# A change to a kernel

A Trainium2 kernel in raw Bass for eight cores. Each change is traced through the code before it is run; then its result is given, and at the end why.

## The inputs

From the reference program:

~~~python
kernel_name = 'mk_decoder_preln_d1_seqx_r2_6950f6'
~~~

The reference program's inputs, by name, type and shape, before any split over the cores:

~~~text
x: float32 [16, 100, 512]
ctx_1024: float32 [16, 722, 512]
L0_attn_qkv_w: float32 [1536, 512]
L0_attn_qkv_b: float32 [1536]
L0_attn_out_w: float32 [512, 512]
L0_attn_out_b: float32 [512]
L0_attn_decay_alpha: float32 [16]
L0_xattn_W_qkv: float32 [512, 1536]
L0_xattn_W_proj: float32 [512, 512]
L0_xattn_b_proj: float32 [512]
L0_ffn_router_w: float32 [16, 512]
L0_ffn_router_b: float32 [16]
L0_ffn_expert_w: float32 [16, 512, 512]
~~~

## The kernel

This version passes the check below. Parts that the changes do not touch are left out, as marked.

~~~python
from contextlib import ExitStack
import concourse.bass as bass
from concourse import mybir
F32 = mybir.dt.float32
F16 = mybir.dt.float16
ALU = mybir.AluOpType
ACT = mybir.ActivationFunctionType
AX = mybir.AxisListType
P = 128
NCORES = 8
B, T, D = 16, 100, 512
LB = B // NCORES
NTK = LB * T
S = 722
H, HD = 16, 32
E = 16
KD = D // P
HB = P // HD
# ... lines 19 to 26 left out
WS = 64.0
SCALE = float(HD) ** -0.5
LN_EPS = 1e-5
EPS = 1e-10
BIG = 3.0e38
PR = 4
PV_LAG = PR - 1
# ... lines 34 to 44 stand in the diff
    return sum(n for _, _, n in PIECES[:piece + 1])
def chunks_of(piece):
    return range(chunks_to(piece) - PIECES[piece][2], chunks_to(piece))
NH = 7
STEPS = [(u, c) for u in range(NU) for c in range(NC)]
# ... lines 50 to 70 stand in the diff
    for _k, _unit in enumerate(_units):
        for _part in range(_parts):
            FILL_AT.setdefault(POINTS[_i + _k * _parts + _part], []).append((_unit, _part, _parts))
for _point, _units in (
        ("tail1", [("E", 4)]), ("tail2", [("X", 1)]), ("tail3", [("E", 5)]), ("tail4", [("T", 1), ("E", 6)]),
        ("tail5", [("R", 1)]), ("tail6", [("G", 1), ("I", 1)])):
# ... lines 77 to 83 left out
FILL = [unit for units in FILL_AT.values() for unit, part, _ in units if part == 0]
FILL_NO = {unit: i for i, unit in enumerate(FILL)}
# ... lines 86 to 93 left out
FULL = list(range(NH, E))
EBANKS = (0, 4, 6, 2)
def decoder_layer(nc, x_in, ctx_in, qkv_w, out_w, xqkv_w, xproj_w, router_w, expert_w, qk_bias, row_bias, decay,
                  ident_in, dist_in, ones_in, y_out):
    gate_dram = nc.dram_tensor("gate_scratch", [LB, E, T], F32, kind="Internal").ap()
    with ExitStack() as stack:
# ... lines 100 to 103 left out
        def at(name, shape, dt):
            n = mybir.dt.size(dt)
            for s in shape[1:]:
                n *= s
            t = nc.alloc_sbuf_tensor_at(name, shape, dt, offset=cursor[0])
            cursor[0] += -(-n // 32) * 32
            assert cursor[0] <= base + room, (name, cursor[0] - base - room)
            return t
# ... lines 112 to 115 left out
        def sem(name):
            return stack.enter_context(nc.semaphore(name))
        ident = at("ident", [P, P], F32)
        rows = at("rows", [T, 3 * D + E], F32)
        vb_row, ob_row, pb_row = (rows[:, i * D:(i + 1) * D] for i in range(3))
        rb_row = rows[:, 3 * D:3 * D + E]
        decay_row = at("decay_row", [T, H], F32)
        qkb_col = at("qkb_col", [P, 2 * KD], F32)
        X = at("X", [T, LB, D], F32)
        xn = ring("xn", LB, [T, D], F32)
        x2e = xn
        nT_hi, nT_lo = pair("nT", [P, KD, NTK])
        attT_hi, attT_lo = pair("attT", [P, KD, NTK])
        qx_hi, qx_lo = pair("qx", [P, KD, NTK])
        router_raw = at("router_raw", [P, KD, E], F32)
        rT_hi, rT_lo = pair("rT", [P, KD, E])
        eps_col = at("eps_col", [P, 1], F32)
        stats, mv = at("stats", [T, LB, 6], F32), at("mv", [T, LB, 2], F32)
# ... lines 134 to 140 stand in the diff
        lg, rep = (at(n, [T, LB, E + 2], F32) for n in ("lg", "rep"))
        top8 = at("top8", [T, LB, 8], F32)
        mask, ex, gate = (at(n, [T, LB, E], F32) for n in ("mask", "ex", "gate"))
        gsum = at("gsum", [T, LB, 8], F32)
        gateT = ring("gateT", LB, [E, T], F32)
        raw = ring("raw", NRAW, [P, KD * D], F32)
        wop_hi, wop_lo = pair("wop", [P, KD, D])
        ew = [None] * ESLOTS
        first = cursor[0]
        wqkv_hi, wqkv_lo = pair("wqkv", [P, 3, KD, D])
# ... lines 151 to 162 left out
        for i, old in enumerate(("wx0", "ctx0", "wx1", "VA0", "wx2")):
            first = cursor[0]
# ... lines 165 to 176 left out
        first = cursor[0]
# ... lines 178 to 184 left out
        first = cursor[0]
# ... lines 186 to 197 left out
        qT, kT = at("qT", [P, KD, NTK], F32), at("kT", [P, KD, NTK], F32)
        probs = ring("probs", LB, [T, HB, KD * T], F32)
        pT = ring("pT", LB, [T, HB, KD * T], F32)
        decay_bias = at("decay_bias", [T, HB, KD * T], F32)
        V1 = ring("V1", LB, [T, D], F32)
        neg_dist = at("neg_dist", [T, T], F32)
# ... lines 204 to 217 stand in the diff
                self.bn, self.var, self.log, self.rec, self.shift, self.xn, self.tr, self.hi, self.lo, self.bias = (
                    sem(f"ln{n}_{s}") for s in ("bn", "var", "log", "rec", "shift", "xn", "tr", "hi", "lo", "bias"))
        ln1, ln2, ln3 = Norm(1), Norm(2), Norm(3)
        ln1_xn1, k_ev, vb_ld = sem("ln1_xn1"), sem("k_ev"), sem("vb_ld")
        qk_mm, qk_ev, v_mm, v_ev = sem("qk_mm"), sem("qk_ev"), sem("v_mm"), sem("v_ev")
        s1_mm, s1_t, s1_max, s1_sub, s1_exp, s1_sum, s1_rec, s1_nrm = (
            sem(f"s1_{n}") for n in ("mm", "t", "max", "sub", "exp", "sum", "rec", "nrm"))
        pT_tr, pT_ev, o1_mm, o1_hi, o1_lo = sem("pT_tr"), sem("pT_ev"), sem("o1_mm"), sem("o1_hi"), sem("o1_lo")
        out_mm, res1, q_mm, q_hi, q_lo = sem("out_mm"), sem("res1"), sem("q_mm"), sem("q_hi"), sem("q_lo")
        fill_mm, fill_hi, fill_free, plain_ev = sem("fill_mm"), sem("fill_hi"), sem("fill_free"), sem("plain_ev")
        ones_ld, qs_ld = sem("ones_ld"), sem("qs_ld")
        ks_ld = [sem(f"ks_ld{p}") for p in range(NU // 2)]
        max_mm, max_rd, max_tr, max_ev = sem("max_mm"), sem("max_rd"), sem("max_tr"), sem("max_ev")
        st_mm, p_exp, p_los, pv_mm = sem("st_mm"), sem("p_exp"), sem("p_los"), sem("pv_mm")
        nrm, att_rd, at_tr, at_hi, at_lo = sem("nrm"), sem("att_rd"), sem("at_tr"), sem("at_hi"), sem("at_lo")
        lg_set, top_dve, lg_exp, x2e_set = (sem(n) for n in ("lg_set", "top_dve", "lg_exp", "x2e_set"))
        gate_out, gate_ld = sem("gate_out"), [[sem(f"gate_ld{b}_{part}") for part in range(2)] for b in range(LB)]
        half_mm, half_mul, plain_mul = sem("half_mm"), sem("half_mul"), sem("plain_mul")
        e_mm, e_mul, e_add, y_st = sem("e_mm"), sem("e_mul"), sem("e_add"), sem("y_st")
        STACK_DMAS = 3
        TOP_STEPS = 16
        def need(eng, s, v):
            if v > 0:
                eng.wait_ge(s, v)
        def filled(eng, unit):
            if unit[0] == "E":
                eng.wait_ge(plain_ev, unit[1] + 1)
            else:
                eng.wait_ge(fill_free, LATER.index(unit) + 1)
        def is_split(eng, piece, kd=None):
# ... lines 248 to 269 left out
        def raw_of(piece):
            n = PIECES[piece][2]
            w = S if n < KD else D
            return raw[piece % NRAW][:, 0:n * w].rearrange("p (k n) -> p k n", k=n)
# ... lines 274 to 309 left out
        def bank(i, n=P, cols=512):
            return psum[0:n, i, 0:cols]
# ... lines 312 to 315 left out
        def fill_bank(unit):
            return FILL_NO[unit] % 2
# ... lines 318 to 320 left out
        ATTEND_BANK, OUT_BANK, LN2_BANK, Q_BANKS, WARM_UP_BANK = 2, 6, 4, (2, 3, 4, 5), 7
# ... lines 322 to 325 left out
        def _(sp):
            def load(piece):
                if piece >= NRAW:
                    is_split(sp, piece - NRAW)
                name, k, n = PIECES[piece]
# ... lines 331 to 344 stand in the diff
            sp.dma_start(qkb_col[:], qk_bias).then_inc(qkb_ld, 16)
            load(2)
            sp.dma_start(vb_row, row_bias[:, 0:D]).then_inc(vb_ld, 16)
            for piece in range(3, PIECE["xqkv", 2] + 1):
                load(piece)
            sp.dma_start(rows[:, D:], row_bias[:, D:]).then_inc(rows_ld, 16)
            sp.dma_start(router_raw[:], router_w).then_inc(router_ld, 16)
            for piece in range(PIECE["wo", 0], PIECE["ctx1", 1] + 1):
                load(piece)
            def stack_queries():
                for r, part in enumerate((qx_hi, qx_lo, qx_hi)):
                    sp.dma_start(QS[HD * r:HD * r + HD, :, :, :], part[:]).then_inc(qs_ld, 16)
            def stack_keys(p):
                filled(sp, ("K", 2 * p + 1, 1))
                if p >= 2:
                    sp.wait_ge(st_mm, (2 * p - 2) * NC)
                two = slice(2 * p % 4, 2 * p % 4 + 2)
                for r, part in enumerate((k_hi, k_hi, k_lo)):
                    sp.dma_start(KS[p % 2][HD * r:HD * r + HD, :, :, :], part[:, two, :]).then_inc(ks_ld[p], 16)
            sp.wait_ge(o1_mm, LB)
            for p in range(2):
                sp.dma_start(KS[p][SROWS:SROWS + 1, :, :, :], ones_in).then_inc(ones_ld, 16)
# ... lines 367 to 401 left out
        def _(pool):
# ... lines 403 to 411 left out
            def add_bias(st, b, bias):
                normalisation(pool, st, b)
                pool.tensor_tensor(X[:, b, :], X[:, b, :], bias, ALU.add).then_inc(st.bias, 1)
# ... lines 415 to 418 left out
            def subtract_max(m):
                pool.wait_ge(s1_max, m + 1)
                with_heads(m, sm_max, ALU.add).then_inc(s1_sub, 1)
            def scale_probs(m):
                pool.wait_ge(s1_rec, m + 1)
                with_heads(m, sm_sum, ALU.mult).then_inc(s1_nrm, 1)
            def split(chunk):
                piece, kd = CHUNKS[chunk]
                if chunk not in ON_POOL:
                    return
                if first_of_engine(chunk):
                    split_place_free(pool, piece)
                pool.wait_ge(split_hi, chunk + 1)
                hi, lo = split_of(piece)
                pool.tensor_tensor(lo[:, kd, :], raw_of(piece)[:, kd, :], hi[:, kd, :],
                                   ALU.subtract).then_inc(split_lo_pool, 1)
            for k in range(2):
                for chunk in chunks_of(PIECE["ctx0", k]):
                    split(chunk)
# ... lines 438 to 451 stand in the diff
            pool.wait_ge(o1_mm, LB)
            pool.memset(VA[1][:, :, :, HD:HD + 1], 1.0).then_inc(pad_set, 1)
            for r in range(PR):
                pool.memset(P_hi[r][:, HB * T:], 0.0).then_inc(pad_set, 1)
                pool.memset(P_lo[r][:, HB * T:], 0.0).then_inc(pad_set, 1)
            for b in range(LB):
                add_bias(ln2, b, pb_row)
            def add_parts(u):
                pool.wait_ge(nrm, 3 * u + 3)
                need(pool, at_tr, u - 1)
                pool.tensor_tensor(att2[u % 2][:], av_hi[:], av_lo[:], ALU.add).then_inc(att_rd, 1)
# ... lines 463 to 474 left out
            def add_expert(i, cols):
# ... lines 476 to 478 left out
                pool.tensor_tensor(a, a, t, ALU.add).then_inc(e_add, 1)
            pool.wait_ge(gate_ld[0][0], 16)
            filled(pool, ("I", 0))
            for e in range(NH):
# ... lines 483 to 485 left out
                pool.tensor_tensor(t, t, g, ALU.mult).then_inc(plain_mul, 1)
                pool.wait_ge(plain_mul, e + 1)
                need(pool, e_add, e)
                pool.tensor_tensor(acc[:, :, tokens(0)], acc[:, :, tokens(0)], t, ALU.add).then_inc(e_add, 1)
# ... lines 490 to 493 left out
            for e in FULL[:-1]:
                pool.wait_ge(e_mul, e - NH + 1)
                add_expert(add_no(e), slice(0, NTK))
        @block.scalar
# ... lines 498 to 506 stand in the diff
                last = act.activation(split_of(piece)[0][:, kd, :], raw_of(piece)[:, kd, :], ACT.Copy,
                                      scale=weight_scale(piece))
                last.then_inc(split_hi, 1)
            def split_piece(name, k=0):
                for chunk in chunks_of(PIECE[name, k]):
                    split(chunk)
            def inverse_std(st, b):
                act.wait_ge(st.var, b + 1)
                act.activation(log_var[:, b:b + 1], mv[:, b, 1:2], ACT.Ln, bias=eps_col[0:T, 0:1]).then_inc(st.log, 1)
                act.wait_ge(st.log, b + 1)
                act.activation(rstd[:, b:b + 1], log_var[:, b:b + 1], ACT.Exp, scale=-0.5).then_inc(st.rec, 1)
            def normalised(st, b):
                act.wait_ge(st.shift, b + 1)
                act.activation(xn[b][:], X[:, b, :], ACT.Identity, bias=shift[:, b:b + 1],
                               scale=rstd[:, b:b + 1]).then_inc(st.xn, 1)
            def turned_hi(st, b, bk):
                act.wait_ge(st.tr, b + 1)
# ... lines 524 to 555 stand in the diff
                act.wait_ge(s1_sub, m + 1)
                act.activation(pr, pr, ACT.Exp).then_inc(s1_exp, 1)
            def turned_probs(m):
                b, hf = m // 2, m % 2
                for j2 in range(2):
                    act.wait_ge(pT_tr, 2 * m + j2 + 1)
                    act.activation(pT[b][:, 2 * hf + j2, :], bank(turn_bank(m, j2), T, KD * T),
                                   ACT.Copy).then_inc(pT_ev, 1)
            def attended_hi(b):
                act.wait_ge(o1_mm, b + 1)
                act.activation(attT_hi[:, :, tokens(b)], blocks(ATTEND_BANK + b, width=T), ACT.Copy).then_inc(o1_hi, 1)
            def evacuate(point):
                for unit in EVACUATE_AT.get(point, []):
                    i, bk = FILL_NO[unit], fill_bank(unit)
                    if unit[0] not in "KVTE":
                        continue
                    act.wait_ge(fill_mm, i + 1)
                    if unit[0] == "E":
                        e = unit[1]
                        need(act, e_add, e - len(plain) + 1)
                        act.wait_ge(st_mm, (NU - 2) * NC)
                        act.activation(plain[e % len(plain)][:], blocks(bk, width=T), ACT.Copy).then_inc(plain_ev, 1)
                        continue
                    if unit[0] == "K":
                        _, u, hf = unit
                        if u >= 4:
                            act.wait_ge(ks_ld[u // 2 - 2], 16 * STACK_DMAS)
                        act.activation(k_hi[:, u % 4, SH * hf:SH * hf + SH], bank(bk, P, SH), ACT.Copy,
                                       scale=1.0 / WS).then_inc(fill_hi, 1)
                    elif unit[0] == "V":
                        _, b, c = unit
                        if c == 0:
                            act.wait_ge(pad_set, 1 if b == 0 else 2)
                        act.activation(VA[b][0:CS[c], c, :, 0:HD], blocks(bk, CS[c], H, HD), ACT.Copy,
                                       scale=1.0 / WS).then_inc(fill_hi, 1)
# ... lines 591 to 630 stand in the diff
                act.activation(QS[SROWS:SROWS + 1, :, f, tokens(b)],
                               psum[SROWS:SROWS + 1, 2, 0:HB * T].rearrange("o (j t) -> o j t", j=HB),
                               ACT.Copy).then_inc(max_ev, 1)
            def attended_again_hi(u):
                b, f = u // KD, u % KD
                act.wait_ge(at_tr, u + 1)
                act.activation(attT_hi[:, f, tokens(b)], psum[:, 6 + u % 2, 300:300 + T], ACT.Copy).then_inc(at_hi, 1)
# ... lines 638 to 643 left out
            for n in range(NSTEP):
# ... lines 645 to 651 left out
                act.activation(P32[r][0:m, :], bank(4 + n % 2, m, HB * T), ACT.Exp, scale=SCALE).then_inc(p_exp, 1)
# ... lines 653 to 673 left out
        def _(dve):
            def split(chunk):
                piece, kd = CHUNKS[chunk]
                if chunk in ON_POOL:
                    return
                if first_of_engine(chunk):
                    split_place_free(dve, piece)
                dve.wait_ge(split_hi, chunk + 1)
                hi, lo = split_of(piece)
                dve.scalar_tensor_tensor(out=lo[:, kd, :], in0=raw_of(piece)[:, kd, :], scalar=weight_scale(piece),
                                         in1=hi[:, kd, :], op0=ALU.mult, op1=ALU.subtract).then_inc(split_lo, 1)
            def split_piece(name, k=0):
                for chunk in chunks_of(PIECE[name, k]):
                    split(chunk)
            def statistics(st, b):
                dve.bn_stats(stats[:, b, :], X[:, b, :]).then_inc(st.bn, 1)
                dve.wait_ge(st.bn, b + 1)
                dve.bn_aggr(mv[:, b, :], stats[:, b, :]).then_inc(st.var, 1)
            def scale_shift(st, b):
                dve.wait_ge(st.rec, b + 1)
                dve.scalar_tensor_tensor(out=shift[:, b:b + 1], in0=mv[:, b, 0:1], scalar=-1.0, in1=rstd[:, b:b + 1],
                                         op0=ALU.mult, op1=ALU.mult).then_inc(st.shift, 1)
            def turned_lo(st, b, bk):
                dve.wait_ge(st.hi, b + 1)
# ... lines 698 to 713 stand in the diff
            for kd in range(KD // 2, KD):
                split(chunks_of(PIECE["qkv", 0])[kd])
            dve.wait_ge(sp_act, 1)
            dve.tensor_scalar(softplus[:, 1, :], softplus[:, 1, :], 1.0, None, ALU.add).then_inc(sp_dve, 1)
            dve.memset(lg[:], BIG).then_inc(lg_set, 1)
            dve.wait_ge(sp_act, 2)
# ... lines 720 to 735 stand in the diff
                                         op1=ALU.add).then_inc(v_ev, 1)
            def half(hf):
                return slice(hf * H // 2, (hf + 1) * H // 2)
            def by_head(b):
                return probs[b][:].rearrange("q j (f k) -> q (j f) k", f=KD)
            def logits(m):
                b, hf = m // 2, m % 2
                dve.wait_ge(s1_mm, b + 1)
                j, bk = slice(2 * hf, 2 * hf + 2), SCORE_BANK + 2 * hf
                dve.scalar_tensor_tensor(out=probs[b][:, j, :], in0=psum[0:T, bk:bk + 2, 0:KD * T], scalar=SCALE,
                                         in1=decay_bias[:, j, :], op0=ALU.mult, op1=ALU.add).then_inc(s1_t, 1)
# ... lines 747 to 751 left out
            def invert_sums(m):
                b, hf = m // 2, m % 2
                dve.wait_ge(s1_exp, m + 1)
                dve.tensor_reduce(sm_sum[b][:, half(hf)], by_head(b)[:, half(hf), :], AX.X, ALU.add).then_inc(s1_sum, 1)
                dve.wait_ge(s1_sum, m + 1)
                dve.reciprocal(sm_sum[b][:, half(hf)], sm_sum[b][:, half(hf)]).then_inc(s1_rec, 1)
            def attended_lo(b):
                dve.wait_ge(o1_hi, b + 1)
                dve.scalar_tensor_tensor(out=attT_lo[:, :, tokens(b)], in0=blocks(ATTEND_BANK + b, width=T), scalar=1.0,
                                         in1=attT_hi[:, :, tokens(b)], op0=ALU.mult, op1=ALU.subtract).then_inc(o1_lo, 1)
# ... lines 762 to 779 left out
            def evacuate(point):
                for unit in EVACUATE_AT.get(point, []):
# ... lines 782 to 805 left out
                    elif kind == "X":
                        b = unit[1]
                        dve.wait_ge(ln2.bias, b + 1)
                        last = dve.scalar_tensor_tensor(out=X[:, b, :], in0=bank(bk, T), scalar=1.0 / WS,
                                                        in1=X[:, b, :], op0=ALU.mult, op1=ALU.add)
                    elif kind == "R":
                        b = unit[1]
                        dve.wait_ge(rows_ld, 16)
# ... lines 814 to 820 left out
                    last.then_inc(fill_free, 1)
                    if kind == "X":
                        filled(dve, unit)
                        statistics(ln3, unit[1])
# ... lines 825 to 852 stand in the diff
            dve.scalar_tensor_tensor(out=rT_lo[:], in0=router_raw[:], scalar=WS, in1=rT_hi[:], op0=ALU.mult,
                                     op1=ALU.subtract).then_inc(router_split, 1)
            split_piece("xqkv", 0)
# ... lines 856 to 878 stand in the diff
                dve.tensor_reduce(negm[:, h:h + 1], psum[0:T, bk:bk + 2, 0:SH], AX.XY, ALU.max,
                                  negate=True).then_inc(max_rd, 1)
            def normalise(u):
                pv = psum[0:T, 6 + u % 2, 0:HB * VW].rearrange("q (j w) -> q j w", w=VW)
                dve.wait_ge(pv_mm, (u + 1) * NC)
                need(dve, att_rd, u)
                dve.reciprocal(rden[:].unsqueeze(2), pv[:, :, HD:HD + 1]).then_inc(nrm, 1)
                dve.wait_ge(nrm, 3 * u + 1)
                scale = rden[:].unsqueeze(2).to_broadcast([T, HB, HD])
                dve.tensor_tensor(av_hi[:], pv[:, :, 0:HD], scale, ALU.mult).then_inc(nrm, 1)
                dve.tensor_tensor(av_lo[:], pv[:, :, HD + 1:VW], scale, ALU.mult).then_inc(nrm, 1)
            def attended_again_lo(u):
                b, f = u // KD, u % KD
                dve.wait_ge(at_hi, u + 1)
                dve.scalar_tensor_tensor(out=attT_lo[:, f, tokens(b)], in0=psum[:, 6 + u % 2, 300:300 + T], scalar=1.0,
                                         in1=attT_hi[:, f, tokens(b)], op0=ALU.mult, op1=ALU.subtract).then_inc(at_lo, 1)
# ... lines 895 to 973 left out
            for e in FULL:
# ... lines 975 to 977 left out
                if e < E - 1:
                    dve.wait_ge(e_mm, e - NH + 1)
                    src = psum[:, bk:bk + 2, 0:2 * NTK].rearrange("p k (f t) -> p k f t", f=2)
                    multiply(add_no(e), e, src, slice(0, NTK)).then_inc(e_mul, 1)
            for half in range(2):
# ... lines 983 to 988 left out
                src = psum[:, EBANKS[(len(FULL) - 1) % 4] + half, 0:2 * NTK].rearrange("p (f t) -> p f t", f=2)
                dve.tensor_tensor(t, src, g, ALU.mult).then_inc(e_mul, 1)
                dve.wait_ge(e_mul, len(FULL) + half)
                dve.wait_ge(e_add, i)
                dve.tensor_tensor(acc[:, ks, :], acc[:, ks, :], t, ALU.add).then_inc(e_add, 1)
        @block.tensor
        def _(pe):
            def product(dst, stationary, moving, arrive=None, part=0, parts=1):
                n = 0
                for kd in range(KD):
                    if arrive is not None and n * parts // (3 * KD) == part:
                        arrive(kd)
                    for a, b in split3(*stationary(kd), *moving(kd)):
                        if n * parts // (3 * KD) == part:
                            mm = pe.matmul(dst, a, b, start=(n == 0), stop=(n == 3 * KD - 1), skip_group_check=parts > 1)
                        n += 1
                return mm
# ... lines 1006 to 1010 left out
                normalisation(pe, st, b)
                transposes(blocks(bk, width=T), xn[b]).then_inc(st.tr, 1)
            def arriving(name, k=0):
# ... lines 1014 to 1032 stand in the diff
                        arriving("qkv", 2) if b == 0 else None).then_inc(v_mm, 1)
            def scores(b):
                for f in range(KD):
                    for j in range(HB):
                        r = slice(HD * j, HD * j + HD)
# ... lines 1038 to 1077 left out
            def fill(point):
# ... lines 1079 to 1126 left out
            pe.wait_ge(qk_ev, KD)
            pe.wait_ge(k_ev, KD)
            scores(0)
            values(0)
            values(1)
# ... lines 1132 to 1157 stand in the diff
            for f in range(KD):
                w = slice(f * P, f * P + P)
# ... lines 1160 to 1166 stand in the diff
                if j == 0:
                    pe.wait_ge(ks_ld[u // 2], 16 * STACK_DMAS)
                need(pe, max_rd, h if h >= HB else h - HB + 2)
                need(pe, max_ev, u)
                for i in range(2):
                    mm = pe.matmul(bank(max_bank(h) + i, T, SH), QS[0:SROWS, j, f, tokens(b)],
# ... lines 1173 to 1182 stand in the diff
                b, f = u // KD, u % KD
                m, r = CS[c], n % PR
                if n == 0:
                    pe.wait_ge(pad_set, 2 + 2 * PR)
# ... lines 1187 to 1191 left out
                for j in range(HB):
# ... lines 1193 to 1195 left out
                    mm = pe.matmul(psum[:, 6 + u % 2, o:o + HD + 1], P_lo[r][0:m, q], VA[b][0:m, c, h, 0:HD + 1],
                                   start=False, stop=(c == NC - 1), skip_group_check=True)
                mm.then_inc(pv_mm, 1)
            def turn_attended(u):
# ... lines 1200 to 1205 stand in the diff
                fill(f"M{j}")
            turn_max(0)
            fill("M4")
            pe.wait_ge(ones_ld, 32)
            for n in range(NSTEP):
# ... lines 1211 to 1221 left out
                    scores_for_max((u + 1) * HB + c)
                if c == 5 and u > 0:
                    turn_attended(u - 1)
                if n >= PV_LAG:
# ... lines 1226 to 1233 stand in the diff
                weighted_values(n)
# ... lines 1235 to 1244 stand in the diff
                    pe.wait_ge(half_mul, HALF_BANKS.index(bk) + 1)
                is_split(pe, PIECE["expert", e])
                expert(e, lambda nb: psum[:, bk, nb * T:nb * T + T], tokens(1)).then_inc(half_mm, 1)
            for i, e in enumerate(FULL):
# ... lines 1249 to 1254 left out
                else:
                    pe.wait_ge(half_mul, max(k + 1 for k, bank in enumerate(HALF_BANKS) if bank in (bk, bk + 1)))
# ... lines 1257 to 1259 left out
def kernel(x, ctx_1024, L0_attn_qkv_w, L0_attn_qkv_b, L0_attn_out_w, L0_attn_out_b, L0_attn_decay_alpha,
# ... lines 1261 to 1266 left out
    def by_rows(w, parts=1):
# ... lines 1268 to 1300 left out
    parts = [got.results[c]["y"].reshape(P, KD, LB, T).transpose(2, 3, 1, 0).reshape(LB, T, D) for c in range(NCORES)]
    return np.concatenate(parts, axis=0)
~~~

## The check

Each version is built for the chip and then run in the instruction-level simulator with its race detector on. The run must end, and the outputs must be finite and agree with the reference within bounds. A version can fail by a data race, a semaphore race, a deadlock, NaN or inf, wrong values, a read of memory that it has not written, or a refusal by the build. The simulator fills memory that was never written with NaN and refuses most reads of bytes that still belong to an earlier tile.

## Change 1, to the kernel above

~~~diff
--- before.py
+++ after.py
@@ -34,11 +34,13 @@
 NRAW = 4
 ESLOTS = 7
 BANKS = 8
-WARM_UP = 20
-IDLE_PRODUCTS = 3
+WARM_UP = 15
+WARM_BETWEEN = 3
+IDLE_PRODUCTS = 5
 PIECES = [("qkv", 0, KD), ("qkv", 1, KD), ("qkv", 2, KD), ("ctx0", 0, KD // 2), ("ctx0", 1, KD // 2), ("xqkv", 1, KD),
           ("xqkv", 2, KD), ("wo", 0, KD), ("xqkv", 0, KD), ("ctx1", 0, KD // 2), ("ctx1", 1, KD // 2), ("wp", 0, KD)]
 PIECES += [("expert", e, KD) for e in range(E)]
+HALVED = [("qkv", 0), ("qkv", 1), ("qkv", 2), ("xqkv", 1)]
 CHUNKS = [(i, kd) for i, (_, _, n) in enumerate(PIECES) for kd in range(n)]
 PIECE = {(name, k): i for i, (name, k, _) in enumerate(PIECES)}
 def chunks_to(piece):
@@ -50,21 +52,23 @@
 STD_AT, NORM_AT, TURN_AT, ROUTE_AT = (5, 2), (5, 3), (5, 4), (6, 0)
 def after(step, n):
     return STEPS[STEPS.index(step) + n]
-IDLE_AT = ((5, 1), (5, 2), (5, 3))
+IDLE_AT = {(5, 1): ("T", 0), (5, 2): ("T", 0), (5, 3): ("T", 0), (5, 5): ("R", 0)}
+IDLE_TAIL = {"tail4": (("T", 1), 10), "tail6": (("G", 1), 8)}
 POINTS = [f"M{j}" for j in range(HB + 1)] + STEPS
 DEALT = [
-    ("M0", 2, [("K", 4, 0), ("K", 4, 1)]),
-    ("M4", 1, [("K", 5, 0)]),
-    ((0, 0), 2, [("K", 5, 1), ("V", 1, 0), ("K", 6, 0), ("K", 6, 1), ("K", 7, 0), ("K", 7, 1)]),
+    ("M0", 2, [("K", 5, 0), ("K", 5, 1)]),
+    ("M4", 1, [("V", 1, 0)]),
+    ((0, 0), 3, [("K", 6, 0), ("K", 6, 1), ("K", 7, 0), ("K", 7, 1)]),
     ((2, 0), 3, [("V", 1, 1), ("V", 1, 2), ("V", 1, 3), ("V", 1, 4), ("V", 1, 5)]), ((4, 3), KD, [("X", 0)]),
     (TURN_AT, 1, [("T", 0)]), (ROUTE_AT, 1, [("R", 0)]), ((6, 1), 2, [("E", 0), ("E", 1), ("E", 2)]),
     ((7, 1), 1, [("G", 0), ("I", 0)]), ((7, 3), 2, [("E", 3)]),
 ]
 FILL_AT = {}
 for _point, _units in (
-        ("F1", [("K", 0, 0), ("K", 0, 1)]), ("F2", [("K", 1, 0)]), ("F3", [("K", 1, 1)]), ("F4", [("V", 0, 0)]),
-        ("F5", [("V", 0, 1)]), ("F6", [("V", 0, 2)]), ("F7", [("V", 0, 3)]), ("F8", [("V", 0, 4), ("K", 2, 0)]),
-        ("F9", [("K", 2, 1)]), ("F10", [("K", 3, 0), ("K", 3, 1), ("V", 0, 5)])):
+        ("F1", [("K", 0, 0)]), ("F2", [("K", 0, 1)]), ("F3", [("K", 1, 0)]), ("F4", [("K", 1, 1)]), ("F5", [("K", 2, 0)]),
+        ("F6", [("K", 2, 1)]), ("F7", [("V", 0, 0)]), ("F8", [("V", 0, 1)]), ("F9", [("V", 0, 2)]), ("F10", [("V", 0, 3)]),
+        ("F11", [("V", 0, 4), ("K", 3, 0)]), ("F12", [("K", 3, 1)]),
+        ("F13", [("V", 0, 5), ("K", 4, 0), ("K", 4, 1)])):
     FILL_AT[_point] = [(unit, 0, 1) for unit in _units]
 for _first, _parts, _units in DEALT:
     _i = POINTS.index(_first)
@@ -134,7 +138,8 @@
         log_var, rstd, shift = (at(n, [T, LB], F32) for n in ("log_var", "rstd", "shift"))
         softplus = at("softplus", [T, 3, H], F32)
         sm_max, sm_sum = ring("sm_max", LB, [T, H], F32), ring("sm_sum", LB, [T, H], F32)
-        negm = at("negm", [T, LB * H], F32)
+        negm = at("negm", [T, LB * H], F16)
+        ident16 = at("ident16", [T, T], F16)
         att2 = ring("att2", 2, [T, HB, HD], F32)
         av_hi, av_lo = at("av_hi", [T, HB, HD], F32), at("av_lo", [T, HB, HD], F32)
         rden = at("rden", [T, HB], F32)
@@ -204,14 +209,14 @@
         assert cursor[0] <= end
         cursor[0] = end
         psum = stack.enter_context(nc.psum_tensor("psum", [P, BANKS, 512], F32))
-        x_ld, ident_ld, rows_ld, qkb_ld, dist_ld, router_ld = (
-            sem(f"{n}_ld") for n in ("x", "ident", "rows", "qkb", "dist", "router"))
-        decay_ld = sem("decay_ld")
-        first_ld = sem("first_ld")
+        ident_ld, rows_ld, qkb_ld, dist_ld, router_ld = (
+            sem(f"{n}_ld") for n in ("ident", "rows", "qkb", "dist", "router"))
+        decay_ld, x_ld = sem("decay_ld"), [sem(f"x_ld{b}") for b in range(LB)]
+        half_ld = {PIECE[piece]: sem("half_ld_{}{}".format(*piece)) for piece in HALVED}
         raw_ld = [sem(f"raw_ld{i}") for i in range(NRAW)]
         split_hi, split_lo, split_lo_pool, router_split = (
             sem(n) for n in ("split_hi", "split_lo", "split_lo_pool", "router_split"))
-        zeros_set, eps_set, pad_set = (sem(f"{n}_set") for n in ("zeros", "eps", "pad"))
+        zeros_set, eps_set, pad_set, ident_set = (sem(f"{n}_set") for n in ("zeros", "eps", "pad", "ident"))
         sp_dve, sp_act, decay_set = sem("sp_dve"), sem("sp_act"), sem("decay_set")
         class Norm:
             def __init__(self, n):
@@ -331,14 +336,19 @@
                 src = {"qkv": qkv_w, "xqkv": xqkv_w, "expert": expert_w, "wo": out_w, "wp": xproj_w,
                        "ctx0": ctx_in[0], "ctx1": ctx_in[1]}[name]
                 src = src[k] if name in ("qkv", "xqkv", "expert") else src
+                if piece in half_ld:
+                    half = slice(0, KD // 2)
+                    sp.dma_start(raw_of(piece)[:, half, :], src[:, half, :]).then_inc(half_ld[piece], 16)
+                    half = slice(KD // 2, KD)
+                    sp.dma_start(raw_of(piece)[:, half, :], src[:, half, :]).then_inc(raw_ld[piece % NRAW], 16)
+                    return
                 if name.startswith("ctx"):
                     src = src[:, k * n:(k + 1) * n, :]
                 sp.dma_start(raw_of(piece), src).then_inc(raw_ld[piece % NRAW], 16)
-            sp.dma_start(X[:], x_in).then_inc(x_ld, 16)
-            first, halves = raw_of(0), (slice(0, KD // 2), slice(KD // 2, KD))
-            sp.dma_start(first[:, halves[0], :], qkv_w[0][:, halves[0], :]).then_inc(first_ld, 16)
+            for b in range(LB):
+                sp.dma_start(X[:, b, :], x_in[:, b, :]).then_inc(x_ld[b], 16)
             sp.dma_start(ident[:], ident_in).then_inc(ident_ld, 16)
-            sp.dma_start(first[:, halves[1], :], qkv_w[0][:, halves[1], :]).then_inc(raw_ld[0], 16)
+            load(0)
             sp.dma_start(decay_row[:], decay).then_inc(decay_ld, 16)
             sp.dma_start(neg_dist[:], dist_in).then_inc(dist_ld, 16)
             load(1)
@@ -438,14 +448,14 @@
             subtract_max(0)
             subtract_max(1)
             scale_probs(0)
+            scale_probs(1)
             subtract_max(2)
-            scale_probs(1)
             subtract_max(3)
-            scale_probs(2)
             pool.wait_ge(rows_ld, 16)
             add_bias(ln1, 0, ob_row)
+            scale_probs(2)
+            add_bias(ln1, 1, ob_row)
             scale_probs(3)
-            add_bias(ln1, 1, ob_row)
             for k in range(2):
                 for chunk in chunks_of(PIECE["ctx1", k]):
                     split(chunk)
@@ -498,9 +508,9 @@
         def _(act):
             def split(chunk):
                 piece, kd = CHUNKS[chunk]
-                if chunk == 0:
-                    act.wait_ge(first_ld, 16)
-                elif kd == 0 or chunk == KD // 2:
+                if kd == 0 and piece in half_ld:
+                    act.wait_ge(half_ld[piece], 16)
+                elif kd == 0 or kd == KD // 2 and piece in half_ld:
                     act.wait_ge(raw_ld[piece % NRAW], 16 * (piece // NRAW + 1))
                 if kd == 0:
                     split_place_free(act, piece)
@@ -524,32 +534,40 @@
                 act.activation(nT_hi[:, :, tokens(b)], blocks(bk, width=T), ACT.Copy).then_inc(st.hi, 1)
             act.preload_act_table_set("natural_log_exp_and_others")
             act.wait_ge(eps_set, 1)
-            for b in range(LB):
-                inverse_std(ln1, b)
+            def split_half(name, k, half):
+                for chunk in chunks_of(PIECE[name, k])[half * KD // 2:(half + 1) * KD // 2]:
+                    split(chunk)
+            inverse_std(ln1, 0)
             normalised(ln1, 0)
-            for kd in range(KD // 2):
-                split(chunks_of(PIECE["qkv", 0])[kd])
-            for b in range(LB):
-                turned_hi(ln1, b, 2 + b)
-            for kd in range(KD // 2, KD):
-                split(chunks_of(PIECE["qkv", 0])[kd])
+            inverse_std(ln1, 1)
+            turned_hi(ln1, 0, 2)
+            split_half("qkv", 0, 0)
+            turned_hi(ln1, 1, 3)
+            split_half("qkv", 0, 1)
             act.wait_ge(sp_dve, 1)
             act.activation(softplus[:, 1, :], softplus[:, 0, :], ACT.Exp).then_inc(sp_act, 1)
+            split_half("qkv", 1, 0)
             act.wait_ge(sp_dve, 2)
             act.activation(softplus[:, 2, :], softplus[:, 1, :], ACT.Ln).then_inc(sp_act, 1)
-            split_piece("qkv", 1)
+            split_half("qkv", 1, 1)
             def qk_out(i):
                 act.wait_ge(qk_mm, i + 1)
                 src = psum[:, 4 + i % 4, 0:NTK]
-                act.activation(qT[:, i, :], src, ACT.Identity, bias=qkb_col[:, i:i + 1],
-                               scale=1.0 / WS).then_inc(qk_ev, 1)
+                turned, done = (qT, qk_ev) if i < KD else (kT, k_ev)
+                act.activation(turned[:, i % KD, :], src, ACT.Identity, bias=qkb_col[:, i:i + 1],
+                               scale=1.0 / WS).then_inc(done, 1)
             act.wait_ge(qkb_ld, 16)
             qk_out(0)
             qk_out(1)
-            split_piece("qkv", 2)
+            split_half("qkv", 2, 0)
             qk_out(2)
             qk_out(3)
+            split_half("qkv", 2, 1)
+            qk_out(4)
+            qk_out(5)
             split_piece("ctx0", 0)
+            qk_out(6)
+            qk_out(7)
             split_piece("ctx0", 1)
             def exponentials(m):
                 pr = probs[m // 2][:, m % 2 * HB // 2:(m % 2 + 1) * HB // 2, :]
@@ -591,40 +609,45 @@
                     else:
                         act.activation(nT_hi[:, :, tokens(unit[1])], blocks(bk, width=T), ACT.Copy).then_inc(fill_hi, 1)
             split_piece("xqkv", 1)
+            split_piece("xqkv", 2)
+            evacuate("F1")
             exponentials(0)
-            split_piece("xqkv", 2)
+            evacuate("F2")
             exponentials(1)
-            evacuate("F1")
+            evacuate("F3")
             turned_probs(0)
+            evacuate("F4")
+            turned_probs(1)
             exponentials(2)
-            evacuate("F2")
-            turned_probs(1)
+            evacuate("F5")
+            split_piece("wo")
             exponentials(3)
-            evacuate("F3")
+            evacuate("F6")
             attended_hi(0)
-            evacuate("F4")
+            evacuate("F7")
             turned_probs(2)
-            split_piece("wo")
-            evacuate("F5")
+            split_piece("xqkv", 0)
+            evacuate("F8")
             turned_probs(3)
-            split_piece("xqkv", 0)
-            evacuate("F6")
+            split_piece("ctx1", 0)
+            evacuate("F9")
+            split_piece("ctx1", 1)
             attended_hi(1)
-            split_piece("ctx1", 0)
-            evacuate("F7")
+            evacuate("F10")
             for b in range(LB):
                 inverse_std(ln2, b)
             for b in range(LB):
                 normalised(ln2, b)
-            evacuate("F8")
+            evacuate("F11")
             for b in range(LB):
                 turned_hi(ln2, b, LN2_BANK + b)
-            split_piece("ctx1", 1)
-            evacuate("F9")
+            evacuate("F12")
             for f in range(KD):
                 act.wait_ge(q_mm, f + 1)
                 act.activation(qx_hi[:, f, :], bank(Q_BANKS[f], P, NTK), ACT.Copy, scale=1.0 / WS).then_inc(q_hi, 1)
-            evacuate("F10")
+            evacuate("F13")
+            act.wait_ge(ident_ld, 16)
+            act.activation(ident16[:], ident[0:T, 0:T], ACT.Copy).then_inc(ident_set, 1)
             def max_out(u):
                 b, f = u // KD, u % KD
                 act.wait_ge(max_tr, u + 1)
@@ -698,16 +721,16 @@
                 dve.scalar_tensor_tensor(out=nT_lo[:, :, tokens(b)], in0=blocks(bk, width=T), scalar=1.0,
                                          in1=nT_hi[:, :, tokens(b)], op0=ALU.mult, op1=ALU.subtract).then_inc(st.lo, 1)
             dve.memset(qx_hi[:], 0.0).then_inc(zeros_set, 1)
-            dve.wait_ge(x_ld, 16)
-            for b in range(LB):
-                statistics(ln1, b)
+            dve.wait_ge(x_ld[0], 16)
+            statistics(ln1, 0)
             scale_shift(ln1, 0)
+            dve.wait_ge(x_ld[1], 16)
+            statistics(ln1, 1)
             dve.wait_ge(ln1.rec, 2)
             dve.tensor_scalar(xn[1][:], X[:, 1, :], mv[:, 1, 0:1], rstd[:, 1:2], ALU.subtract, ALU.mult).then_inc(ln1_xn1, 1)
-            for kd in range(KD // 2):
-                split(chunks_of(PIECE["qkv", 0])[kd])
             for b in range(LB):
                 turned_lo(ln1, b, 2 + b)
+                split(chunks_of(PIECE["qkv", 0])[b])
             dve.wait_ge(decay_ld, 16)
             dve.scalar_tensor_tensor(out=softplus[:, 0, :], in0=decay_row[:], scalar=-1.0, in1=decay_row[:], op0=ALU.mult,
                                      op1=ALU.min).then_inc(sp_dve, 1)
@@ -720,16 +743,7 @@
             dve.scalar_tensor_tensor(out=softplus[:, 0, :], in0=decay_row[:], scalar=0.0, in1=softplus[:, 2, :],
                                      op0=ALU.max, op1=ALU.add).then_inc(sp_dve, 1)
             split_piece("qkv", 1)
-            dve.wait_ge(qkb_ld, 16)
-            def keys_out(i):
-                dve.wait_ge(qk_mm, i + 1)
-                dve.tensor_scalar(kT[:, i - KD, :], psum[:, 4 + i % 4, 0:NTK], 1.0 / WS, qkb_col[:, i:i + 1], ALU.mult,
-                                  ALU.add).then_inc(k_ev, 1)
-            for kd in range(KD):
-                split(chunks_of(PIECE["qkv", 2])[kd])
-                if kd % 2 == 1:
-                    keys_out(KD + kd - 1)
-                    keys_out(KD + kd)
+            split_piece("qkv", 2)
             def v_out(b):
                 dve.wait_ge(v_mm, b + 1)
                 dve.scalar_tensor_tensor(out=V1[b][:], in0=bank(VALUE_BANK + b, T), scalar=1.0 / WS, in1=vb_row, op0=ALU.mult,
@@ -825,28 +839,31 @@
             dve.wait_ge(decay_set, HB)
             logits(0)
             logits(1)
+            split_piece("xqkv", 1)
             largest(0)
             largest(1)
+            logits(2)
+            logits(3)
+            evacuate("F1")
             dve.wait_ge(vb_ld, 16)
             v_out(0)
-            split_piece("xqkv", 1)
+            evacuate("F2")
             v_out(1)
-            logits(2)
-            logits(3)
             invert_sums(0)
+            evacuate("F3")
+            invert_sums(1)
             largest(2)
-            invert_sums(1)
+            evacuate("F4")
             largest(3)
-            evacuate("F1")
             split_piece("xqkv", 2)
-            evacuate("F2")
+            evacuate("F5")
             invert_sums(2)
-            evacuate("F3")
+            evacuate("F6")
+            attended_lo(0)
             invert_sums(3)
-            attended_lo(0)
-            evacuate("F4")
             split_piece("wo")
-            evacuate("F5")
+            evacuate("F7")
+            evacuate("F8")
             dve.wait_ge(router_ld, 16)
             dve.tensor_scalar(rT_hi[:], router_raw[:], WS, None, ALU.mult).then_inc(router_split, 1)
             dve.wait_ge(router_split, 1)
@@ -856,23 +873,23 @@
             dve.wait_ge(out_mm, 1)
             residual(0, bank(OUT_BANK, T), ln1.bias, res1)
             statistics(ln2, 0)
-            evacuate("F6")
+            evacuate("F9")
             attended_lo(1)
-            evacuate("F7")
+            evacuate("F10")
             dve.wait_ge(out_mm, 2)
             residual(1, bank(OUT_BANK + 1, T), ln1.bias, res1)
             statistics(ln2, 1)
             for b in range(LB):
                 scale_shift(ln2, b)
-            evacuate("F8")
+            evacuate("F11")
             for b in range(LB):
                 turned_lo(ln2, b, LN2_BANK + b)
-            evacuate("F9")
+            evacuate("F12")
             for f in range(KD):
                 dve.wait_ge(q_hi, f + 1)
                 dve.scalar_tensor_tensor(out=qx_lo[:, f, :], in0=bank(Q_BANKS[f], P, NTK), scalar=1.0 / WS,
                                          in1=qx_hi[:, f, :], op0=ALU.mult, op1=ALU.subtract).then_inc(q_lo, 1)
-            evacuate("F10")
+            evacuate("F13")
             def maximum(h):
                 dve.wait_ge(max_mm, h + 1)
                 bk = max_bank(h)
@@ -1014,19 +1031,26 @@
                 return lambda kd: is_split(pe, PIECE[name, k], kd)
             def keep_warm(bk, operand, n):
                 for _ in range(n):
-                    pe.matmul(bank(bk, P, 2 * NTK), operand[:, 0, 0:P], operand[:, 0:2, :], start=True, stop=True)
+                    pe.matmul(bank(bk, P, 2 * NTK), operand[:, 0, 0:P], operand[:, 0:2, 0:NTK], start=True, stop=True)
             pe.wait_ge(zeros_set, 1)
             keep_warm(WARM_UP_BANK, qx_hi, WARM_UP)
             pe.wait_ge(ident_ld, 16)
             for b in range(LB):
                 turn_tokens(ln1, b, 2 + b)
+                keep_warm(WARM_UP_BANK, qx_hi, WARM_BETWEEN)
             pe.wait_ge(ln1.lo, LB)
-            for i in range(2 * KD):
-                need(pe, qk_ev, min(i - 3, KD))
+            def rows_of(i, part=0, parts=1):
                 w, f = i // KD, slice(i % KD * P, i % KD * P + P)
-                product(psum[:, 4 + i % 4, 0:NTK], lambda kd: (wqkv_hi[:, w, kd, f], wqkv_lo[:, w, kd, f]),
-                        lambda kd: (nT_hi[:, kd, :], nT_lo[:, kd, :]),
-                        arriving("qkv", w) if i % KD == 0 else None).then_inc(qk_mm, 1)
+                return product(psum[:, 4 + i % 4, 0:NTK], lambda kd: (wqkv_hi[:, w, kd, f], wqkv_lo[:, w, kd, f]),
+                               lambda kd: (nT_hi[:, kd, :], nT_lo[:, kd, :]),
+                               arriving("qkv", w) if i % KD == 0 else None, part, parts)
+            for i in range(KD):
+                rows_of(i, 0, 2)
+            for i in range(KD):
+                rows_of(i, 1, 2).then_inc(qk_mm, 1)
+            for i in range(KD, 2 * KD):
+                pe.wait_ge(qk_ev, i - KD + 1)
+                rows_of(i).then_inc(qk_mm, 1)
             def values(b):
                 product(bank(VALUE_BANK + b, T), lambda kd: (nT_hi[:, kd, tokens(b)], nT_lo[:, kd, tokens(b)]),
                         lambda kd: (wqkv_hi[:, 2, kd, :], wqkv_lo[:, 2, kd, :]),
@@ -1132,26 +1156,29 @@
             pe.wait_ge(s1_t, 2)
             scores(1)
             fill("F1")
+            fill("F2")
+            fill("F3")
             pe.wait_ge(v_ev, LB)
             turn_probs(0)
-            fill("F2")
+            fill("F4")
             turn_probs(1)
-            fill("F3")
+            fill("F5")
+            fill("F6")
             attend(0)
-            fill("F4")
+            fill("F7")
             turn_probs(2)
-            fill("F5")
+            fill("F8")
             turn_probs(3)
             project_out(0)
-            fill("F6")
+            fill("F9")
             attend(1)
-            fill("F7")
+            fill("F10")
             project_out(1)
-            fill("F8")
+            fill("F11")
             pe.wait_ge(pT_ev, 8)
             for b in range(LB):
                 turn_tokens(ln2, b, LN2_BANK + b)
-            fill("F9")
+            fill("F12")
             pe.wait_ge(ln2.lo, LB)
             pe.wait_ge(o1_lo, LB)
             pe.wait_ge(res1, LB)
@@ -1160,7 +1187,7 @@
                 product(bank(Q_BANKS[f], P, NTK), lambda kd: (wx[0][0][:, kd, w], wx[0][1][:, kd, w]),
                         lambda kd: (nT_hi[:, kd, :], nT_lo[:, kd, :]),
                         arriving("xqkv", 0) if f == 0 else None).then_inc(q_mm, 1)
-            fill("F10")
+            fill("F13")
             def scores_for_max(h):
                 u = h // HB
                 b, f, j = u // KD, u % KD, h % HB
@@ -1173,10 +1200,12 @@
                                    KS[u // 2 % 2][0:SROWS, j, u % 2, SH * i:SH * i + SH], start=True, stop=True)
                 mm.then_inc(max_mm, 1)
             def turn_max(u):
+                if u == 0:
+                    pe.wait_ge(ident_set, 1)
                 pe.wait_ge(max_rd, (u + 1) * HB)
                 for j in range(HB):
                     mm = pe.matmul(psum[SROWS:SROWS + 1, 2, j * T:j * T + T], negm[:, u * HB + j:u * HB + j + 1],
-                                   ident[0:T, 0:T], start=True, stop=True)
+                                   ident16[:], start=True, stop=True)
                 mm.then_inc(max_tr, 1)
             def weighted_values(n):
                 u, c = n // NC, n % NC
@@ -1200,6 +1229,9 @@
                 pe.wait_ge(att_rd, u + 1)
                 pe.transpose(psum[:, 6 + u % 2, 300:300 + T], att2[u % 2][:].rearrange("q j d -> q (j d)"),
                              ident[0:T, 0:T]).then_inc(at_tr, 1)
+            def warm_until(unit, n):
+                filled(pe, FILL[FILL_NO[unit] - 2])
+                keep_warm(fill_bank(unit), wop_hi, n)
             pe.wait_ge(qs_ld, 16 * STACK_DMAS)
             for j in range(HB):
                 scores_for_max(j)
@@ -1226,8 +1258,7 @@
                     weighted_values(n - PV_LAG)
                 fill((u, c))
                 if (u, c) in IDLE_AT:
-                    filled(pe, FILL[FILL_NO["T", 0] - 2])
-                    keep_warm(fill_bank(("T", 0)), nT_hi, IDLE_PRODUCTS)
+                    warm_until(IDLE_AT[u, c], IDLE_PRODUCTS)
                 if c == HB - 1 and u + 1 < NU:
                     turn_max(u + 1)
             for n in range(NSTEP - PV_LAG, NSTEP):
@@ -1235,10 +1266,13 @@
             fill("tail1")
             turn_attended(NU - 1)
             for i in range(2, 6):
+                if f"tail{i}" in IDLE_TAIL:
+                    warm_until(*IDLE_TAIL[f"tail{i}"])
                 fill(f"tail{i}")
             pe.wait_ge(at_lo, NU)
             for e in range(NH):
                 if e == 2:
+                    warm_until(*IDLE_TAIL["tail6"])
                     fill("tail6")
                 bk = HALF_BANKS[e]
                 if bk in HALF_BANKS[:e]:
~~~

### Trace

1. Hunks in order.
 - Constants: WARM_UP 15, WARM_BETWEEN 3, IDLE_PRODUCTS 5, new `HALVED`.
 - Fill tables: F1 to F13, K4 moved to F13, V(1,0) to M4; `IDLE_AT` and `IDLE_TAIL` become dictionaries.
 - SBUF: `negm` is F16, `ident16` is new.
 - Semaphores: `x_ld` is a list, `first_ld` goes, `half_ld` and `ident_set` arrive.
 - SP: half loads for four pieces, X loaded per batch.
 - Pool: `scale_probs` and `add_bias` reordered.
 - ACT: halves wait, ln1 order, `qk_out` also makes kT, F order, ident16 copy.
 - DVE: x waits, `keys_out` removed, F order.
 - PE: keep_warm slice, q rows in two parts, fills, `turn_max` with ident16, `warm_until`.

2. Half loads. Piece 5 (xqkv1) uses slot 1. `is_split(sp, piece - NRAW)` on piece 1 precedes both DMAs. The first half brings half_ld[5] to 16, the second brings raw_ld[1] from 16 to 32. ACT at kd 0 waits `half_ld[piece]` at 16, and at kd 2 waits raw_ld[1] at 16*(5//4+1)=32. Each semaphore has one DMA in flight, which is what the Trainium skill on DMA asks for. Pieces 0, 1 and 2 wait for 16 in the same way. Context pieces have kd 0 and 1 only and take the `kd == 0` branch. DVE reads raw only after `split_hi`.

3. Is `split_hi` still raised in chunk order? ACT now splits qkv0 halves, qkv1 halves, qkv2 halves, ctx0 0, ctx0 1, xqkv1, xqkv2, wo, xqkv0, ctx1 0, ctx1 1. That is PIECES order. DVE splits chunks 0 and 1 between the turned_lo calls, then 2 and 3, then qkv1, qkv2, xqkv1, xqkv2, wo, xqkv0: also ascending.

4. The ln1 start. DVE: `x_ld[0]`, statistics 0, shift 0 (rec 1), `x_ld[1]`, statistics 1, rec 2, xn[1]. ACT: inverse_std 0, normalised 0 (shift 1), inverse_std 1 (var 2), turned_hi 0. No cycle arises. ACT does chunks 0 and 1 between the two turned_hi calls; DVE's split of chunk 0 needs split_hi 1, raised before turned_hi 1. softplus: sp_dve 1 follows DVE's chunk 1; sp_act 1 follows ACT's chunk 3; sp_dve 2 comes before ACT's Ln. It closes.

5. Q rows in parts. `rows_of(i, 0, 2)` runs n=0..5 (kd 0 and 1) into banks 4..7; part 1 runs n=6..11. For i=0 the arrive calls at n=0, 3 fall in part 0 and at 6, 9 in part 1, so every half is awaited. Could interleaving clear another group's bits? The Trainium skill's PSUM page limits the clear to one bank, and the four groups have four banks. Warm-up's bank 7 precedes i=3 in PE order, and i=3 starts with start=True. For i=4, `qk_ev` 1 shows bank 4 read; for i=7, `qk_ev` 4 shows bank 7 read.

6. kT now comes from ACT. `turned[:, i % KD, :]` with `k_ev`; PE still waits `k_ev, KD` before scores(0). ACT waits qkb_ld first; DVE's removed qkb wait served only `keys_out`. qk_out(4) needs qkv1's lo, which DVE produces without waiting on k_ev.

7. First attention cycle. PE: scores(1), F1, F2, F3, v_ev. F3 (K10, index 2, bank 0) needs K00 evacuated. ACT does xqkv1, xqkv2, F1; DVE does logits 0..3 and largest 0, 1, then F1. logits(2) needs scores(1), which needs s1_t 2 only. v_out follows F1 and F2 on DVE, which need no v_ev. PE turn_probs(0) needs scale 0: invert 0 needs exponentials(0), which needs subtract 0. ACT F3 follows exponentials(1); DVE F3 precedes invert 1; pool scale 1 precedes subtract 2, and DVE's invert 1 precedes largest 2. No knot here.

8. Middle trips. ACT turned_probs(0), F4, turned_probs(1), exponentials(2), F5, wo, exponentials(3), F6, attended_hi(0). DVE largest 2, F4, largest 3, xqkv2, F5, invert 2, F6, attended_lo(0), invert 3. PE attend(0) follows F6; F6 (K21) needs K11, evacuated at F4. exponentials(3) needs subtract 3, raised by largest 3. Pool add_bias(ln1,1) before scale 3 waits only on ln1 and rows. PE turn_probs(2) needs scale 2, from invert 2, which DVE reaches before F6. Progress holds.

9. ctx1 moved up on ACT: ctx1 1 is now before `attended_hi(1)`. Its raw slot 2 needs piece 6 split, done by DVE after largest 3. `split_place_free` is left out. A wait there on o1_mm 2 could be met, since PE attend(1) needs F9 (V02 after V00) and turned_probs(3), earlier on ACT. A wait on out_mm 2 would lock. The printed lines show none.

10. F11 to F13. Indices: V04 10, K30 11, K31 12, V05 13, K40 14, K41 15. ACT and DVE order matches PE: F11 before turned ln2, F12 after, F13 after the q products. K40's evacuation waits `ks_ld[0]` 48; stack_keys(0) needs K11 filled, which is far earlier. If SP stacks queries first, q_hi and q_lo also precede F13 on both engines. SP's order after `ones_in` is left out. V(1,0) at M4 waits pad_set 2, set after o1_mm.

11. F16 maxima. `negm` is written by a max reduce into SBUF; a max sums nothing, so the rounding is one conversion. The matmul has both operands F16, and the identity's 1.0 is exact, so QS's row receives the rounded value. Whether the builder objects to F16 here is not documented; the Trainium skill does not say. ident16 is written after `ident_ld` and read after `ident_set` 1. SBUF grows by 224-64=160 bytes; the total cannot be formed.

12. warm_until. `wop_hi` is [P,4,512], sliced 0:200, giving N=400 into 400 columns. Who wrote it? X0's four parts at (4,3)..(5,0) are the xproj product and come before (5,1) in PE order. T0-2 is V15; R0-2 is X0, which T0 at (5,4) already depends on; T1-2 is X1; G1-2 is E6, the previous owner of the same bank. Each wait precedes the write, so the old reader has finished. HALF_BANKS is left out; the G1 fill writes that same bank at that point regardless.

13. Weighing: no printed line yields a fault. The riskiest new access is the keep-warm write to a fill bank, closed by `filled(pe, FILL[FILL_NO[unit] - 2])`. Residual doubt sits on the unseen place-free waits and on the builder's view of F16. The forecast is a pass.

Verdict before the run: it passes the check (chance of passing: 79 in 100).

### Result

The version passed the check. It also gave the right result on a Trainium2 chip.

## Why change 1 passed

A near version failed with a semaphore race:

~~~text
SemaphoreRace: DVE (I-1120) waits for semaphore $100 x_ld >= 16, which can be met by SP (I-166) (incremented it to 16) and also by SP (I-167) (incremented it to 32): on hardware the wait may pass after either.
~~~

From that version to this one:

~~~diff
--- before.py
+++ after.py
@@ -210,7 +210,7 @@
         cursor[0] = end
         psum = stack.enter_context(nc.psum_tensor("psum", [P, BANKS, 512], F32))
-        x_ld, ident_ld, rows_ld, qkb_ld, dist_ld, router_ld = (
-            sem(f"{n}_ld") for n in ("x", "ident", "rows", "qkb", "dist", "router"))
-        decay_ld = sem("decay_ld")
+        ident_ld, rows_ld, qkb_ld, dist_ld, router_ld = (
+            sem(f"{n}_ld") for n in ("ident", "rows", "qkb", "dist", "router"))
+        decay_ld, x_ld = sem("decay_ld"), [sem(f"x_ld{b}") for b in range(LB)]
         half_ld = {PIECE[piece]: sem("half_ld_{}{}".format(*piece)) for piece in HALVED}
         raw_ld = [sem(f"raw_ld{i}") for i in range(NRAW)]
@@ -347,5 +347,5 @@
                 sp.dma_start(raw_of(piece), src).then_inc(raw_ld[piece % NRAW], 16)
             for b in range(LB):
-                sp.dma_start(X[:, b, :], x_in[:, b, :]).then_inc(x_ld, 16)
+                sp.dma_start(X[:, b, :], x_in[:, b, :]).then_inc(x_ld[b], 16)
             sp.dma_start(ident[:], ident_in).then_inc(ident_ld, 16)
             load(0)
@@ -722,8 +722,8 @@
                                          in1=nT_hi[:, :, tokens(b)], op0=ALU.mult, op1=ALU.subtract).then_inc(st.lo, 1)
             dve.memset(qx_hi[:], 0.0).then_inc(zeros_set, 1)
-            dve.wait_ge(x_ld, 16)
+            dve.wait_ge(x_ld[0], 16)
             statistics(ln1, 0)
             scale_shift(ln1, 0)
-            dve.wait_ge(x_ld, 32)
+            dve.wait_ge(x_ld[1], 16)
             statistics(ln1, 1)
             dve.wait_ge(ln1.rec, 2)
~~~

The place that could most easily have broken is the new pair of X loads. SP issues two DMAs with no wait between them, and DVE starts `statistics(ln1, 0)` after the first alone. The kept line is `sp.dma_start(X[:, b, :], x_in[:, b, :]).then_inc(x_ld[b], 16)`, with `dve.wait_ge(x_ld[0], 16)` and `dve.wait_ge(x_ld[1], 16)`. Each semaphore has a single incrementer.

The near version put both DMAs on one `x_ld` and waited for 16, then 32. Its message names SP I-166 and I-167 as either able to meet DVE's wait for 16. Only the semaphore, and with it the second wait's value, differs.

The message reports that either DMA may meet the wait, and the Trainium skill's DMA page gives the reason: two DMAs in flight must not share a semaphore when a wait is meant for the first alone, because partial completions of the second can fill the first's count. A wait for the full total, such as `pe.wait_ge(ones_ld, 32)` over two DMAs, does not have this fault. On that page X's 100 partitions give k = 10, so SP itself writes 6 at once for each DMA; 12 from the pair, and four engine completions reach 16. No chip run of the near version is given. Before the change one DMA loaded all of X, so one wait for 16 sufficed.

The half loads follow the same pattern: `half_ld[piece]` for the first half, `raw_ld[piece % NRAW]` for the second.

The trace in hindsight. The forecast was right. Step 2 carries the deciding rule, "Each semaphore has one DMA in flight", but applies it to the half loads. Step 4 lists the waits on `x_ld` without testing why there are two semaphores, so the likeliest break went unexamined.

Step 3 is false in "DVE splits chunks 0 and 1 between the turned_lo calls": the loop runs turned_lo 0, chunk 0, turned_lo 1, chunk 1, so only chunk 0 lies between. The ascending order still holds.

Step 7 is false in "v_out follows F1 and F2 on DVE": DVE runs F1, v_out(0), F2, v_out(1), so v_out(0) comes before F2. PE issues F1, F2 and F3 before its wait on `v_ev`, so the conclusion stands. Step 1 says that `IDLE_TAIL` becomes a dictionary, but it is new in this change; only `IDLE_AT` was converted.

Steps 9, 10 and 12 rested partly on left-out lines (`split_place_free`, SP's order, `HALF_BANKS`). The pass settles that the build accepts the F16 operands of step 11 and that no place-free wait locks ACT; the chip run agrees.

To carry over. When one DMA is divided so that a consumer can start on the first part, check that each part that is waited for alone while another is in flight has its own completion semaphore; a wait for 16 on a shared one can be met by increments of either.
